# A change to a kernel

A Trainium2 kernel in raw Bass. Each change is traced through the code before it is run; then its result is given, and at the end why.

## The inputs

From the reference program:

~~~python
kernel_name = 'mk_seq_preln_d4_jaxref_r8_9cc96e'
~~~

The reference program's inputs, by name, type and shape:

~~~text
L0_attn_x: float32 [1, 1024, 256]
L0_attn_qn_g: float32 [256]
L0_attn_qn_b: float32 [256]
L0_attn_kvn_g: float32 [256]
L0_attn_kvn_b: float32 [256]
L0_attn_Wq: float32 [256, 256]
L0_attn_bq: float32 [256]
L0_attn_Wkv: float32 [256, 512]
L0_attn_bkv: float32 [512]
L0_attn_Wo: float32 [256, 256]
L0_attn_bo: float32 [256]
L0_attn_ln_g: float32 [16]
L0_attn_ln_b: float32 [16]
L0_ffn_W1: float32 [1024, 256]
L0_ffn_W2: float32 [256, 1024]
L0_ffn_W3: float32 [1024, 256]
L1_attn_WQ_w: float32 [256, 256]
L1_attn_WQ_b: float32 [256]
L1_attn_WK_w: float32 [256, 256]
L1_attn_WK_b: float32 [256]
L1_attn_WV_w: float32 [256, 256]
L1_attn_WV_b: float32 [256]
L1_attn_WO_w: float32 [256, 256]
L1_attn_WO_b: float32 [256]
L1_ffn_w_gate: float32 [256, 1024]
L1_ffn_w_up: float32 [256, 1024]
L1_ffn_w_down: float32 [1024, 256]
L2_attn_W: float32 [512, 256]
L2_attn_b: float32 [512]
L2_ffn_gate_w: float32 [256, 8]
L2_ffn_w_gate_up: float32 [8, 256, 1024]
L2_ffn_w_down: float32 [8, 512, 256]
L2_ffn_shared_gate_up: float32 [256, 1024]
L2_ffn_shared_down: float32 [512, 256]
L3_attn_wq: float32 [256, 256]
L3_attn_wk: float32 [256, 256]
L3_attn_wv: float32 [256, 256]
L3_attn_wo: float32 [256, 256]
L3_ffn_w_gate_up: float32 [2048, 256]
L3_ffn_w_proj: float32 [256, 1024]
~~~

## The kernel

This version passes the check below. Parts that the changes do not touch are left out, as marked.

~~~python
from contextlib import ExitStack
import numpy as np
import concourse.bass as bass
from concourse import mybir
P = 128
N = 1024
D = 256
T = N // P
KD = D // P
H = 1024
HEADS = 16
HD = D // HEADS
# ... lines 13 to 17 left out
CH = 512
NC = N // CH
E = 8
# ... lines 21 to 26 left out
AX = mybir.AxisListType
class Chain:
    def __init__(self, eng, sem):
        self.eng, self.sem, self.n, self.base = eng, sem, 0, 0
    def step(self, ins):
        self.n += 1
        ins.then_inc(self.sem, 1)
        self.eng.wait_ge(self.sem, self.base + self.n)
# ... lines 35 to 39 left out
    steps = [(k, b, a) for k in range(KD) for b, a in (SPLIT if n == 2 else ((0, 0),))]
    return [step + (i == 0, i == len(steps) - 1) for i, step in enumerate(steps)]
def weight_parts(pool, raw, parts, ready, chain_sem):
    pool.wait_ge(*ready)
    pool.tensor_copy(parts[0][:], raw).then_inc(chain_sem, 1)
    pool.wait_ge(chain_sem, 1)
    pool.tensor_tensor(parts[1][:], raw, parts[0][:].bitcast(F32), ALU.subtract)
def sem(nc, own, name):
    own.append(nc.alloc_semaphore(name=name))
    return own[-1]
# ... lines 50 to 52 left out
        own = []
# ... lines 54 to 61 left out
def norm_stage(nc, ctx, m, tag, rotary_norm=None, parts=False, side_work=None, loads=(), ident_ready=None,
               scales_ready=None, second_half=None, keep=None):
# ... lines 64 to 70 left out
        def sb(name, shape, dt=F32):
            return tmp.enter_context(nc.sbuf_tensor(tag + name, shape, dt))
        xn = sb("xn", [P, T, D]) if keep is None else keep
# ... lines 74 to 80 left out
        ps = tmp.enter_context(nc.psum_tensor(tag + "ps", [P, 8, CH], F32))
        block = tmp.enter_context(nc.Block())
        PAIRS = T // 2
# ... lines 84 to 179 left out
        def _(sp):
            for dst, src, s in loads:
                sp.dma_start(dst, src, allow_slow_non_contiguous=True).then_inc(s, 16)
        if side_work is not None:
            @block.gpsimd
            def _(pool):
                side_work(pool)
# ... lines 187 to 204 left out
    mm, z_s, table, turned, centred, squared, var_s, std_s, norm_s, vec, first = (sem(nc, own, "rot" + x) for x in names)
# ... lines 206 to 209 left out
        def sb(name, shape, dt=F32):
            return tmp.enter_context(nc.sbuf_tensor("rot" + name, shape, dt))
        raw = sb("raw", [P, T, NH2, HD])
# ... lines 213 to 217 left out
        ps = tmp.enter_context(nc.psum_tensor("rotps", [P, T, CH], F32))
        block = tmp.enter_context(nc.Block())
# ... lines 220 to 225 left out
        def wide(a, c):
            return stat(a, c).unsqueeze(2).to_broadcast([P, CT * NH2, HD])
# ... lines 228 to 233 left out
        def _(pe):
            pe.wait_ge(*w_ready)
            for t in range(T):
                for part, x in enumerate((xq, xk)):
                    for k in range(KD):
                        ins = pe.matmul(ps[:, t, part * D:part * D + D], x[:, k, t * P:t * P + P],
                                        w[:, k, part * D:part * D + D], start=(k == 0), stop=(k == KD - 1))
                ins.then_inc(mm, 1)
# ... lines 242 to 293 left out
        def _(pool):
            pool.wait_ge(table, 4)
            for c in range(1, CHUNKS):
                pool.wait_ge(z_s, c + 1)
                pool.tensor_tensor(pairs(cross, c, 0), pairs(raw, c, 1), table_of(sn, c, 0), ALU.mult).then_inc(turned, 1)
                pool.tensor_tensor(pairs(cross, c, 1), pairs(raw, c, 0), table_of(sn, c, 1), ALU.mult).then_inc(turned, 1)
                pool.tensor_tensor(chunk(z, c), chunk(raw, c), table_of(cc, c), ALU.mult).then_inc(turned, 1)
        @block.scalar
        def _(act):
            for i in range(CHUNKS + 1):
                if i < CHUNKS:
                    act.wait_ge(centred, i + 1)
                    act.activation(heads(cross, i), heads(z, i), ACT.Square).then_inc(squared, 1)
                if i > 0:
                    act.wait_ge(var_s, i)
                    act.activation(stat(sd, i - 1), stat(var, i - 1), ACT.Sqrt, bias=m.eps5[:], scale=1.0 / HD)\
                       .then_inc(std_s, 1)
# ... lines 311 to 313 left out
        src = m.scratch[w, part, g * GH * HD:(g + 1) * GH * HD, :].rearrange("(h d) n -> d h n", d=HD)
# ... lines 315 to 317 left out
def split_stage(nc, own, m, tag, v_all, xs, ws, v_bias, w_ready, bias, scale=None, z=None):
    names = ("_full", "_whole", "_high", "_rest", "_mid", "_low", "_v_full")
    full, whole_s, high, rest_s, mid, low, v_full = (sem(nc, own, tag + x) for x in names)
    UNITS = [(f, w, c) for f in range(KD) for w in range(2) for c in range(NC)]
    with ExitStack() as tmp:
        parts = m.parts.rearrange("p (w f i n) -> p w f i n", w=2, f=KD, i=3)
        whole, rest = (tmp.enter_context(nc.sbuf_tensor(tag + n, [P, 2, CH], F32)) for n in ("whole", "rest"))
        ps = tmp.enter_context(nc.psum_tensor(tag + "ps", [P, len(UNITS), CH], F32))
        block = tmp.enter_context(nc.Block())
# ... lines 327 to 376 left out
        def _(pool):
            for u in range(len(UNITS)):
                pool.wait_ge(mid, u + 1)
                pool.tensor_tensor(part(u, 2), rest[:, u % 2, :], part(u, 1), ALU.subtract).then_inc(low, 1)
        @block.sync
        def _(sp):
            def write(n):
                f, w = n // 2, n % 2
                sp.wait_ge(low, (n + 1) * NC)
                dst = m.scratch[w, :, f * P:f * P + P, :].rearrange("i p n -> p i n")
# ... lines 387 to 402 left out
def interleave(lead=1.05):
# ... lines 404 to 411 left out
        last = max(u for u in range(NEXP) if PER_HEAD * (j + 1) - 1 in chunks[u])
# ... lines 413 to 416 left out
def attention_stage(nc, ctx, m, tag, v_all, oT):
# ... lines 418 to 426 left out
    with ExitStack() as tmp:
        def sb(name, shape, dt=F32):
            return tmp.enter_context(nc.sbuf_tensor(tag + name, shape, dt))
        def pb(name, shape, dt=F32):
            return tmp.enter_context(nc.psum_tensor(tag + name, shape, dt))
        probs = sb("probs", [P, NP, CH])
        vg = sb("vg", [P, T, GH, 32])
        mx = sb("mx", [P, T, 2])
# ... lines 435 to 441 left out
        block = tmp.enter_context(nc.Block())
# ... lines 443 to 446 left out
        def _(pe):
# ... lines 448 to 466 left out
            def scores(g, u, first, last):
# ... lines 468 to 473 left out
                elif not (first and u < TB):
                    behind = TB if u < TB else banks
# ... lines 476 to 557 left out
        def _(pool):
            for g in range(GROUPS):
                for kt in range(T):
                    if g > 0:
                        pool.wait_ge(pv_done, (g - 1) * NST + STEPS.index((NC - 1, kt)) + 1)
                    pool.tensor_copy(vg[:, kt, :, :], v_all[:, g, kt, :, :]).then_inc(v_ready, 1)
# ... lines 564 to 589 left out
        def _(sp):
            for n in range(2, 4):
                sp.wait_ge(m.written[n], 16)
            for g in range(1, GROUPS):
                sp.wait_ge(m.stacked, g * STACK_SIGNALS)
                for w in range(2):
                    read_stack(sp, m, g, w)
@stage
def out_stage(nc, ctx, m, tag, w, w_ready, bias, oT=None, att=None, turned=None):
    names = ("_tr1", "_norm", "_tr2", "_aT", "_mm", "_res", "_rz", "_had_mm", "_had_b", "_had_v", "_biased")
    tr1, norm, tr2, aT_s, mm, res, rzs, had_mm, had_b, had_v, biased = (sem(nc, ctx, tag + x) for x in names)
    with ExitStack() as tmp:
        def sb(name, shape, dt=F32):
            return tmp.enter_context(nc.sbuf_tensor(tag + name, shape, dt))
# ... lines 604 to 612 left out
        block = tmp.enter_context(nc.Block())
        @block.tensor
        def _(pe):
            def first(t):
# ... lines 617 to 654 left out
        def _(act):
            if turned is not None:
                for i in range(4):
                    act.wait_ge(had_mm, i + 1)
                    act.activation(b1[:, 2 * i:2 * i + 2, :], ps_h[:, i % 2], ACT.Copy, scale=1.0 / 32).then_inc(had_b, 1)
            for t in range(T):
                act.wait_ge(tr2, t + 1)
                if t >= 2:
                    act.wait_ge(mm, t - 1)
                act.activation(aT[:, t % 2, :], ps2[:, t % 2, 0:D], ACT.Copy).then_inc(aT_s, 1)
        @block.vector
        def _(dve):
            def normalise(t):
# ... lines 668 to 671 left out
                dve.reciprocal(rz[:, t % 2, :, :], heads[:, :, HD:HD + 1]).then_inc(rzs, 1)
                dve.wait_ge(rzs, t + 1)
                dve.tensor_tensor(a_tm[:, t % 2, :].rearrange("p (h d) -> p h d", d=HD), heads[:, :, 0:HD],
                                  rz[:, t % 2, :, :].to_broadcast([P, HEADS, HD]), ALU.mult).then_inc(norm, 1)
# ... lines 676 to 682 left out
            def butterflies(level):
# ... lines 684 to 691 left out
                dve.tensor_tensor(bv[:, :, 1, :], av[:, :, 0, :], av[:, :, 1, :], ALU.subtract).then_inc(had_v, 1)
            for i in range(T + 2):
                if i < T and att is None:
                    normalise(i)
                if turned is not None and i in (2, 4, 6):
                    butterflies(i // 2 - 1)
                if i >= 2:
# ... lines 699 to 740 stand in the diff
        ids_f = sb("ids_f", [P, NB])
        ids_i = sb("ids_i", [P, NB], mybir.dt.int32)
        slot_f = sb("slot_f", [P, 2, T])
# ... lines 744 to 751 stand in the diff
        index = m.index.unsqueeze(1).to_broadcast([P, T, E])
        @block.tensor
# ... lines 754 to 769 stand in the diff
                    ins = pe.matmul(ps_count, m.all_ones[:], sel[:, t, :], start=(t == 0), stop=(t == T - 1))
                pe.matmul(ps_rank, m.before[:], sel[:], start=True, stop=False, skip_group_check=True)
                for t in range(T - 1):
# ... lines 773 to 775 left out
                ins.then_inc(ranks, 1)
            def gate_up(u):
                kind, a, f = UNITS[u]
                if kind == "block":
                    pe.wait_ge(xe, a + 1)
                    if a == 0:
                        pe.wait_ge(*raws_ready)
# ... lines 783 to 794 left out
            def turn_x(b):
                pe.wait_ge(got[b % XS], 16 * (b // XS + 1))
                if b >= 1:
                    pe.wait_ge(xe, b)
                for k in range(KD):
                    ins = pe.transpose(ps[:, 7, k * BS:k * BS + BS], x_in[:, b % XS, k * P:k * P + P], m.ident[:])
                ins.then_inc(xt, 1)
            def turn_h(u):
# ... lines 803 to 815 stand in the diff
                    pe.wait_ge(ye, b)
                for f in range(FT):
                    w = dn_raw[:, bass.ds(expert[b], 1), f, :].rearrange("p a n -> p (a n)")
                    ins = pe.matmul(ps[:, 6, 0:D], hT[:, b % 2, f, :], w, start=(f == 0), stop=(f == FT - 1))
                ins.then_inc(yd, 1)
# ... lines 821 to 834 stand in the diff
            for u, (kind, a, f) in enumerate(UNITS):
                if u == B0:
                    pe.wait_ge(ids, 1)
                    for b in range(NB):
                        expert[b] = pe.value_load(ids_i[0:1, b:b + 1], min_val=0, max_val=E - 1)
# ... lines 840 to 915 stand in the diff
                                         m.steps[:, 0:T].unsqueeze(1).to_broadcast([P, E, T]), ALU.is_gt))
# ... lines 917 to 925 stand in the diff
                                         ends[:].unsqueeze(1).to_broadcast([P, NB, E]), ALU.is_ge))
# ... lines 927 to 933 stand in the diff
                ins.then_inc(added, 1)
# ... lines 935 to 1001 stand in the diff
    names = ("_gu", "_sg", "_h", "_hp", "_down", "_added", "_sq", "_acc", "_sum", "_rms", "_inv", "_hi", "_whi", "_wlo")
    gu, sgs, hs, hp, down, added, sqs, acc_s, sum_s, rms, inv, hi, whi, wlo = (sem(nc, ctx, tag + x) for x in names)
    U = NC * ft
    W = ft * P
    TC = CH // P
# ... lines 1007 to 1010 left out
    with ExitStack() as tmp:
        def sb(name, shape, dt=F32):
            return tmp.enter_context(nc.sbuf_tensor(tag + name, shape, dt))
# ... lines 1014 to 1024 left out
        block = tmp.enter_context(nc.Block())
# ... lines 1026 to 1136 left out
        def _(dve):
# ... lines 1138 to 1145 left out
            def add(base, p, c):
# ... lines 1147 to 1151 left out
                for t in range(TC):
                    xt = m.x[:, c * TC + t, :]
# ... lines 1154 to 1201 left out
            def _(pool):
                for n in range(U):
                    pool.wait_ge(sqs, n + 1)
                    to = acc[:, n // ft, :]
                    if n % ft == 0:
                        ins = pool.tensor_copy(to, sq[:, n % 2, :])
                    else:
                        pool.wait_ge(acc_s, n)
                        ins = pool.tensor_tensor(to, to, sq[:, n % 2, :], ALU.add)
                    ins.then_inc(acc_s, 1)
        if loads is not None:
            @block.sync
            def _(sp):
                loads(sp, wlo)
        if out is not None:
            @block.sync
            def _(sp):
                for c in range(NC):
                    sp.wait_ge(added, c + 1)
                    dst = out[0][c * CH:c * CH + CH, :].rearrange("(t p) d -> p t d", p=P)
                    sp.dma_start(dst, m.x[:, c * TC:(c + 1) * TC, :]).then_inc(out[1], 16)
                sp.wait_ge(out[1], 16 * NC)
        if side_work is not None:
            @block.gpsimd
            def _(pool):
                side_work(pool)
@stage
def sparse_ffn_stage(nc, ctx, m, tag, raw, parts, ready):
    names = ("_gu", "_sg", "_h", "_cast", "_keep", "_down", "_added", "_abs", "_cmp", "_cnt", "_whi", "_wlo", "_sel")
    gu, sgs, hs, cast, keep, down, added, abss, cmps, cnt_s, whi, wlo, sel = (sem(nc, ctx, tag + x) for x in names)
    TC = CH // P
    NB = H // P // 4
    NU = NC * NB
    with ExitStack() as tmp:
        def sb(name, shape, dt=F32):
            return tmp.enter_context(nc.sbuf_tensor(tag + name, shape, dt))
# ... lines 1238 to 1246 left out
        block = tmp.enter_context(nc.Block())
        PAIRS = {(0, 1): 0, (0, 2): 1, (1, 2): 3, (0, 3): 2, (1, 3): 4, (2, 3): 5}
# ... lines 1249 to 1319 left out
        def _(dve):
# ... lines 1321 to 1327 left out
            def add(c):
                dve.wait_ge(down, (c + 1) * NB)
                for t in range(TC):
                    xt = m.x[:, c * TC + t, :]
# ... lines 1332 to 1339 left out
            def count(b):
                dve.wait_ge(cmps, b + 1)
                steps = (((0, x(0, 1), x(0, 2), ALU.add), (1, x(1, 2), x(1, 3), ALU.add),
# ... lines 1343 to 1350 left out
            def select_one(b, j):
                op, v = ((ALU.is_ge, 2.0), (ALU.is_gt, 0.0), (ALU.is_gt, -1.0), (ALU.is_lt, 2.0))[j]
                dve.wait_ge(cnt_s, 8 * b + 4 + j + 1)
                dve.scalar_tensor_tensor(out=h[:, b % 2, j, :], in0=cnt[:, j, :], scalar=v,
                                         in1=h[:, b % 2, j, :], op0=op, op1=ALU.mult).then_inc(sel, 1)
            def low_one(b, j):
                dve.wait_ge(cast, 4 * b + j + 1)
                dve.tensor_tensor(hpart[:, 1, j, :], h[:, b % 2, j, :], hpart[:, 0, j, :].bitcast(F32),
                                  ALU.subtract).then_inc(keep, 1)
# ... lines 1360 to 1367 left out
            for b in range(NU):
                for j, work in enumerate((compare, count, select, low_part)):
                    n = b * 4 + j
                    dve.wait_ge(sgs, n + 1)
                    if j == 0 and b >= 2:
                        dve.wait_ge(keep, 4 * b - 4)
                    dve.tensor_tensor(h[:, b % 2, j, :], sg[:, n % 2, :], ps_u[:, n % 2, :], ALU.mult).then_inc(hs, 1)
# ... lines 1375 to 1382 left out
            for j in range(5):
                if j < 4:
                    select_one(NU - 1, j)
                if j > 0:
# ... lines 1387 to 1393 stand in the diff
        hid = tmp.enter_context(nc.sbuf_tensor("rec_hid", [P, KD, N], F32))
        ps = tmp.enter_context(nc.psum_tensor("rec_ps", [P, 8, CH], F32))
        block = tmp.enter_context(nc.Block())
        ORDER = [(f, c) for f in (0, 2, 1, 3) for c in range(NC)]
# ... lines 1398 to 1412 left out
                        ins.then_inc(tr, 1)
        @block.scalar
        def _(act):
            for n, (f, c) in enumerate(ORDER):
# ... lines 1417 to 1422 stand in the diff
                dve.wait_ge(ga, 4 * k + 4)
                dve.tensor_tensor_scan(hid[:, k, :], gv[:, k, :], gv[:, 2 + k, :], 0.0, ALU.mult, ALU.add)\
                   .then_inc(sc, 1)
            for k in range(KD):
                for half in range(2):
                    dve.wait_ge(tr, 2 * k + half + 1)
                    xt = m.x[:, 4 * half:4 * half + 4, k * P:k * P + P]
                    dve.tensor_tensor(xt, ps[:, 2 * k + half, :].rearrange("p (t d) -> p t d", t=4), xt, ALU.add)
@stage
def single_key_stage(nc, own, m, w, w_ready, att, blocks):
    names = ("mm", "ready", "chain", "ex", "used", "turned", "copied", "k_copied")
    mm, ready, chain, ex, used, turned, copied, k_copied = (sem(nc, own, "one_" + x) for x in names)
    RING = 3
    with ExitStack() as tmp:
        def sb(name, shape):
            return tmp.enter_context(nc.sbuf_tensor("one_" + name, shape, F32))
        s, mx, pr = (sb(n, [P, T, HEADS]) for n in ("s", "mx", "pr"))
        ps = tmp.enter_context(nc.psum_tensor("one_qkv", [P, RING, 2, CH], F32))
        ps_b = tmp.enter_context(nc.psum_tensor("one_blocks", [P, 2, N], BF16))
        block = tmp.enter_context(nc.Block())
        def bank(n):
            dst = blocks[n][1]
# ... lines 1445 to 1451 left out
        def _(pe):
            pe.wait_ge(*w_ready)
            for t in range(T):
                if t >= RING:
                    pe.wait_ge(used, t - RING + 1)
# ... lines 1457 to 1505 left out
class Ternary:
    G = 64
    def __init__(self, nc, stack, ctx, raw, w, ready):
        self.raw, self.w, self.ready = raw, w, ready
        self.size = TERN // PIECES
        self.done = ctx.enter_context(nc.semaphore("tern_done"))
        NG = self.size // self.G
        def sb(name, shape, dt):
            return stack.enter_context(nc.sbuf_tensor(name, shape, dt))
        self.a, self.b = (sb(n, [P, NG, self.G], BF16) for n in ("tern_a", "tern_b"))
        self.total, self.limit = (sb(n, [P, NG, 1], F32) for n in ("tern_total", "tern_limit"))
        self.scale = sb("tern_scale", [P, NG, 1], BF16)
    def step(self, dve, piece, n):
        NG, G = self.size // self.G, self.G
        groups = lambda t: t[:, piece * self.size:(piece + 1) * self.size].rearrange("p (g e) -> p g e", e=G)
        wide = lambda v: v[:].to_broadcast([P, NG, G])
        bits = lambda t: t.bitcast(mybir.dt.uint16)
        w = groups(self.w)
        before = piece * (TERN_STEPS + 1) + n
# ... lines 1525 to 1532 left out
        elif n == 2:
            after(0)
            dve.tensor_scalar(self.scale[:], self.total[:], 1.0 / G, 1e-8, ALU.mult, ALU.max).then_inc(self.done, 1)
            dve.scalar_tensor_tensor(out=self.a[:], in0=w, scalar=-1.0, in1=w, op0=ALU.mult, op1=ALU.max)
            after(1)
            dve.tensor_scalar(self.limit[:], self.scale[:], 257.0 / 512.0, None, ALU.mult).then_inc(self.done, 1)
        elif n == 3:
            after(1)
            dve.tensor_tensor(self.b[:], self.a[:], wide(self.limit), ALU.is_gt).then_inc(self.done, 1)
        elif n == 4:
            after(1)
            dve.tensor_tensor(self.a[:], self.b[:], wide(self.scale), ALU.mult).then_inc(self.done, 1)
# ... lines 1545 to 1548 left out
        elif n == 6:
            after(1)
            dve.tensor_tensor(self.a[:], self.b[:], w, ALU.subtract).then_inc(self.done, 1)
# ... lines 1552 to 1554 left out
def build(nc, ap, out):
    with ExitStack() as ctx:
        m = Mem()
        def sb(name, shape, dt=F32, stack=ctx):
            return stack.enter_context(nc.sbuf_tensor(name, shape, dt))
        m.x = sb("x", [P, T, D])
        m.ident = sb("ident", [P, P])
        m.identb = sb("identb", [P, P], BF16)
        m.above = sb("above", [P, P], BF16)
        m.had = sb("had", [P, P])
        m.ones = sb("ones", [P, 1])
        m.eps5 = sb("eps5", [P, 1])
# ... lines 1567 to 1572 stand in the diff
        s = {n: ctx.enter_context(nc.semaphore("load_" + n)) for n in
             ("x", "x_rest", "consts", "l0", "wa0", "a", "l1", "wa1", "a1", "wa2", "b", "zeroed", "experts", "wa3", "raw", "out")}
        made = {n: ctx.enter_context(nc.semaphore("made_" + n)) for n in ("wp1", "wp2")}
        m.consts_ready = (s["consts"], 16 * 5)
        rows = lambda a: a.rearrange("(k p) n -> p k n", p=P)
        wide = lambda a: a.partition_broadcast(P)
        column = lambda a: a.rearrange("(k p) -> p k", p=P)
        I = H // 2
        def on(name, loads):
            return [(dst, src, s[name]) for dst, src in loads]
        def attn_weights(dst, ws):
            return [(dst[:, :, i * D:i * D + D], rows(ap[w])) for i, w in enumerate(ws)]
        def ffn_buffers(stack, tag, width, raw=True, parts=2):
# ... lines 1586 to 1599 left out
        def stack_buffers(stack, layer):
            m.stacks = [sb(n + layer, [P, GROUPS, GH, N], BF16, stack=stack) for n in ("qs", "ks")]
            m.parts = sb("parts" + layer, [P, 2 * KD * 3 * N], BF16, stack=stack)[:]
            m.scratch = nc.dram_tensor("scratch" + layer, [2, 3, D, N], BF16, kind="Internal").ap()
# ... lines 1604 to 1606 left out
        def attention(stack, layer, v_all, wa, ready, bias, turned=None):
# ... lines 1608 to 1610 left out
        with ExitStack() as ffn0:
            raw0 = tuple(sb(n, sh, stack=ffn0) for n, sh in (("raw0_gu", [P, KD, 2 * H]), ("raw0_dn", [P, H // P, D])))
            with ExitStack() as l1w:
                wa1 = sb("wa1", [P, KD, 4 * D], stack=l1w)
                with ExitStack() as l0:
# ... lines 1616 to 1623 left out
                    first = on("consts", [(m.ident[:], ap["c_ident"]), (above32[:], ap["c_above"])])
# ... lines 1625 to 1638 left out
                    with nc.Block() as block:
                        @block.sync
                        def _(sp):
                            for half, n in enumerate(("x", "x_rest")):
                                tiles = slice(half * T // 2, (half + 1) * T // 2)
                                sp.dma_start(m.x[:, tiles, :], ap["x"].rearrange("(t p) d -> p t d", p=P)[:, tiles, :])\
                                  .then_inc(s[n], 16)
                        @block.vector
                        def _(dve):
                            dve.memset(m.ones[:], 1.0)
                            dve.memset(m.ones_row[:], 1.0)
                            dve.memset(m.eps5[:], 1e-5)
                            dve.memset(m.epsf[:], float(np.finfo(np.float32).eps))
                            dve.wait_ge(s["x"], 16)
# ... lines 1653 to 1670 left out
                with ExitStack() as tmp:
                    _, parts = ffn_buffers(tmp, "f0", H, raw=False)
# ... lines 1673 to 1681 left out
                loads = on("l1", [(l1b[:, i * D:i * D + D], wide(ap["L1_attn_W%s_b" % n])) for i, n in ((2, "V"), (3, "O"))]
# ... lines 1683 to 1687 left out
                               side_work=lambda pool: pad_values(pool, v_all))
                    split_stage(nc, ctx, m, "s1", v_all, m.xp, wp1, l1b[:, 2 * D:3 * D], (s["l1"], 64), qk_bias)
                attention(l1, "1", v_all, wa1, (s["wa1"], 64), l1b[:, 3 * D:4 * D])
# ... lines 1691 to 1744 stand in the diff
            for k in range(KD):
                for r in range(0, 2 * H // P, 8):
                    blocks.append(([tern[0][:, r + i, k * P:k * P + P] for i in range(8)],
# ... lines 1748 to 1761 left out
def host_arrays(inputs):
# ... lines 1763 to 1770 left out
    for to, of in (("W1T", "L0_ffn_W1"), ("W3T", "L0_ffn_W3"), ("W2T", "L0_ffn_W2"), ("WQT", "L1_attn_WQ_w"),
                   ("WKT", "L1_attn_WK_w"), ("WVT", "L1_attn_WV_w"), ("WOT", "L1_attn_WO_w"), ("L2WT", "L2_attn_W"),
                   ("L3QT", "L3_attn_wq"), ("L3KT", "L3_attn_wk"), ("L3VT", "L3_attn_wv"), ("L3OT", "L3_attn_wo")):
# ... lines 1774 to 1778 left out
    for n in ("ln_g", "ln_b"):
        a[n + "_rows"] = np.repeat(np.tile(i["L0_attn_" + n], P // HD)[:, None], 2 * KD, axis=1)
# ... lines 1781 to 1785 left out
    freqs = np.arange(0, HD, 2, dtype=np.float32) / np.float32(HD) * np.log(np.float32(30000.0))
    ang = (np.arange(N, dtype=np.float32)[:, None] * freqs[None, :].astype(np.float32)).astype(np.float64)
    co, si = np.cos(ang), np.sin(ang)
# ... lines 1789 to 1794 stand in the diff
    import concourse.bacc as bacc
    from concourse.bass_utils import run_bass_kernel_spmd
    arrays = host_arrays(inputs)
# ... lines 1798 to 1805 left out
~~~

## The check

Each version is built for the chip and then run in the instruction-level simulator with its race detector on. The run must end, and the outputs must be finite and agree with the reference within bounds. A version can fail by a data race, a semaphore race, a deadlock, NaN or inf, wrong values, a read of memory that it has not written, or a refusal by the build. The simulator fills memory that was never written with NaN and refuses most reads of bytes that still belong to an earlier tile. The race detector takes semaphore waits and drains, with what follows from them, as order. Queue order serves between TensorE's matmuls and transposes, except in the row-tile case below; on another engine it does not order a compute instruction's write after an earlier compute instruction's read, whatever the distance. It also counts as data races, when nothing orders them, two engines on one PSUM bank and 32-partition quadrant, reads included; two matmuls from different row tiles of one tiling mode into one bank and quadrant; and two Pool instructions in which different Q7 cores both read or both write the same 16 partitions, the cores being counted from each operand's start partition. A wait on an engine's compute instruction covers its earlier compute instructions. Most reads of SBUF or PSUM bytes last written under another tensor's name are refused, padding included.

## Change 1, to the kernel above

~~~diff
--- before.py
+++ after.py
@@ -699,42 +699,43 @@
                     add(i - 2)
 BS = 128
 NB = 23
+ROW = D + 2
+DEST, WEIGHT = D, D + 1
 @stage
-def moe_stage(nc, own, m, tag, sh, raws, tern, sh_ready, raws_ready, xs, ys, zeroed):
-    names = ("_logits", "_rows", "_turned", "_ex", "_route", "_picked", "_ranks", "_slots", "_placed", "_ids",
+def moe_stage(nc, own, m, tag, sh, raws, tern, sh_ready, raws_ready, xs, ys, zeroed, tern_loads):
+    names = ("_logits", "_ex", "_route", "_picked", "_ranks", "_slots", "_copied", "_placed", "_ids",
              "_gu", "_sg", "_h", "_used", "_added", "_xt", "_xe", "_ht", "_he", "_y", "_ye", "_sums")
-    (logits, rows_s, turned, ex, route, picked, ranks, slots, placed, ids,
+    (logits, ex, route, picked, ranks, slots, copied, placed, ids,
      gu, sgs, hs, used, added, xt, xe, ht, he, yd, ye, sums) = (sem(nc, own, tag + x) for x in names)
     I = H // 2
     FT = I // P
     TC = CH // P
-    UNITS = [("shared", 0, f) for f in range(FT)] + [("block", b, 0) for b in range(NB)] + \
-            [("shared", 1, f) for f in range(FT)]
-    B0 = FT
-    B1 = FT + NB
-    XS, YS = 4, 3
+    UNITS = [("shared", c, f) for c in range(NC) for f in range(FT)] + [("block", b, 0) for b in range(NB)]
+    B0 = NC * FT
+    LAST = len(UNITS)
+    XS, YS = 8, 4
     PAIRS = T // 2
     got = [sem(nc, own, tag + "_got%d" % i) for i in range(XS)]
-    outs = [sem(nc, own, tag + "_out%d" % i) for i in range(YS)]
+    sent = [sem(nc, own, tag + "_sent%d" % i) for i in range(YS)]
     back = [sem(nc, own, tag + "_back%d" % i) for i in range(PAIRS)]
     gu_raw, dn_raw = raws
+    xn = m.xn
     with ExitStack() as tmp:
         def sb(name, shape, dt=F32):
             return tmp.enter_context(nc.sbuf_tensor(tag + name, shape, dt))
         sg = sb("sg", [P, 2, CH])
         h = sb("h", [P, 2, CH])
-        hT = sb("hT", [P, 2, FT, BS])
-        x_in = sb("x_in", [P, XS, D])
+        hT = m.xT[:, 0, :].rearrange("p (i f n) -> p i f n", i=2, f=FT)
+        x_in = sb("x_in", [P, XS, ROW])
         xT_b = sb("xT_b", [P, 2, KD, BS])
-        y = sb("y", [P, YS, D])
+        y = m.xT[:, 1, :].rearrange("p (i d) -> p i d", i=YS)
         y_back = gu_raw[:, 0:2].rearrange("p e k n -> p (e k n)").rearrange("p (i t d) -> p i t d", i=2, t=T)
-        rows = sb("rows", [E, N])
-        lg, eq, sel32 = (sb(n, [P, T, E]) for n in ("lg", "eq", "sel32"))
+        lg, eq, at = (sb(n, [P, T, E]) for n in ("lg", "eq", "at"))
         one = sb("one", [P, 2, T, E])
         where = sb("where", [P, 2, T, E])
         sel = sb("sel", [P, T, E], BF16)
         top = sb("top", [P, 2, T, 1])
-        mx, sm, ix = (sb(n, [P, T, 1]) for n in ("mx", "sm", "ix"))
+        ix, lead, odds, total = (sb(n, [P, T, 1]) for n in ("ix", "lead", "odds", "total"))
         over = sb("over", [P, E, T])
         blocks_of, ends, starts = (sb(n, [P, E]) for n in ("blocks_of", "ends", "starts"))
         past = sb("past", [P, NB, E])
@@ -744,8 +745,7 @@
         slot_i = sb("slot_i", [P, 2, T], mybir.dt.int32)
         ps = tmp.enter_context(nc.psum_tensor(tag + "ps", [P, 8, CH], F32))
         ps_o = ps[:, 4:6, :].rearrange("p b (t d) -> p (b t) d", d=D)
-        ps_rows = ps[:, 6:8, :].rearrange("p b n -> p (b n)")
-        ps_turned = ps[:, 6, 0:T * E].rearrange("p (t e) -> p t e", e=E)
+        ps_lg = ps[:, 6, 0:T * E].rearrange("p (t e) -> p t e", e=E)
         ps_rank = ps[:, 7, 0:T * E].rearrange("p (t e) -> p t e", e=E)
         ps_count = ps[:, 6, T * E:T * E + E]
         block = tmp.enter_context(nc.Block())
@@ -754,16 +754,11 @@
         def _(pe):
             def router_products():
                 pe.wait_ge(*m.gate_ready)
-                for c in range(NC):
+                for t in range(T):
                     for k in range(KD):
-                        ins = pe.matmul(ps_rows[0:E, c * CH:c * CH + CH], m.gate_w[:, k, :],
-                                        m.xT[:, k, c * CH:c * CH + CH], start=(k == 0), stop=(k == KD - 1))
+                        ins = pe.matmul(ps_lg[:, t, :], m.xT[:, k, t * P:t * P + P], m.gate_w[:, k, :],
+                                        start=(k == 0), stop=(k == KD - 1))
                 ins.then_inc(logits, 1)
-            def router_turn():
-                pe.wait_ge(rows_s, 1)
-                for t in range(T):
-                    ins = pe.transpose(ps_turned[:, t, :], rows[:, t * P:t * P + P], m.ident[0:E, 0:E])
-                ins.then_inc(turned, 1)
             def count():
                 pe.wait_ge(picked, 1)
                 for t in range(T):
@@ -803,13 +798,12 @@
                 b = UNITS[u][1]
                 pe.wait_ge(hs, u + 1)
                 if b < 2:
-                    pe.wait_ge(added, 1)
+                    pe.wait_ge(added, NC)
                 else:
                     pe.wait_ge(he, b - 1)
                 for f in range(FT):
                     ins = pe.transpose(ps[:, 4 + b % 2, f * BS:f * BS + BS], h[:, u % 2, f * P:f * P + P], m.ident[:])
                 ins.then_inc(used, 1)
-                ht_of[b] = u + 1
             def down(b):
                 pe.wait_ge(he, b + 1)
                 if b >= 1:
@@ -821,14 +815,13 @@
             def shared_down(u):
                 _, c, f = UNITS[u]
                 pe.wait_ge(hs, u + 1)
-                if c == 1 and f == 0:
-                    pe.wait_ge(he, NB)
+                if c > 0 and f == 0:
+                    pe.wait_ge(added, c)
                 for t in range(TC):
                     ins = pe.matmul(ps_o[:, t, :], h[:, u % 2, t * P:t * P + P], sh[1][:, f, :],
                                     start=(f == 0 and t % 2 == 0), stop=(f == FT - 1 and t % 2 == 1),
                                     skip_group_check=True)
                 ins.then_inc(used, 1)
-            ht_of = {}
             expert = {}
             router_products()
             pe.wait_ge(*sh_ready)
@@ -840,76 +833,70 @@
                     turn_x(0)
                 gate_up(u)
                 if u == 0:
-                    router_turn()
-                if u == 2:
                     count()
-                if B0 <= u < B1 - 1:
+                if B0 <= u < LAST - 1:
                     turn_x(a + 1)
                 if u > 0:
                     if UNITS[u - 1][0] == "shared":
                         shared_down(u - 1)
                     else:
                         turn_h(u - 1)
-                if B0 + 2 <= u < B1 + 2:
+                if u >= B0 + 2:
                     down(u - 2 - B0)
-            shared_down(len(UNITS) - 1)
+            turn_h(LAST - 1)
+            down(NB - 2)
+            down(NB - 1)
         @block.scalar
         def _(act):
-            act.wait_ge(logits, 1)
-            act.activation(rows[:], ps_rows[0:E, :], ACT.Copy).then_inc(rows_s, 1)
+            def x_part(b):
+                act.wait_ge(xt, b + 1)
+                act.activation(xT_b[:, b % 2], ps[:, 7, 0:KD * BS].rearrange("p (k n) -> p k n", k=KD), ACT.Copy)\
+                   .then_inc(xe, 1)
+            def h_part(b):
+                act.wait_ge(used, B0 + b + 1)
+                if b >= 2:
+                    act.wait_ge(yd, b - 1)
+                act.activation(hT[:, b % 2].rearrange("p f n -> p (f n)"), ps[:, 4 + b % 2, :], ACT.Copy).then_inc(he, 1)
+            act.activation(xn[:, 1, :, 0:D], xn[:, 0, :, 0:D], ACT.Copy).then_inc(copied, 1)
+            act.wait_ge(ex, 1)
+            act.activation(odds[:], lead[:], ACT.Exp).then_inc(ex, 1)
             for u, (kind, a, f) in enumerate(UNITS):
                 if u == B0:
-                    act.wait_ge(xt, 1)
-                    act.activation(xT_b[:, 0], ps[:, 7, 0:KD * BS].rearrange("p (k n) -> p k n", k=KD), ACT.Copy)\
-                       .then_inc(xe, 1)
+                    x_part(0)
                 act.wait_ge(gu, u + 1)
                 if u >= 2:
                     act.wait_ge(hs, u - 1)
                 act.activation(sg[:, u % 2, :], ps[:, u % 2, :], ACT.Silu).then_inc(sgs, 1)
-                if u == 0:
-                    act.wait_ge(ex, 1)
-                    act.activation(lg[:], lg[:], ACT.Exp).then_inc(ex, 1)
-                if B0 <= u < B1 - 1:
-                    b = a + 1
-                    act.wait_ge(xt, b + 1)
-                    act.activation(xT_b[:, b % 2], ps[:, 7, 0:KD * BS].rearrange("p (k n) -> p k n", k=KD), ACT.Copy)\
-                       .then_inc(xe, 1)
-                if B0 + 1 <= u < B1 + 1:
-                    b = u - 1 - B0
-                    act.wait_ge(used, u)
-                    if b >= 2:
-                        act.wait_ge(yd, b - 1)
-                    act.activation(hT[:, b % 2].rearrange("p f n -> p (f n)"), ps[:, 4 + b % 2, :], ACT.Copy).then_inc(he, 1)
+                if B0 <= u < LAST - 1:
+                    x_part(a + 1)
+                if u > B0:
+                    h_part(a - 1)
+            h_part(NB - 1)
         @block.vector
         def _(dve):
             c = Chain(dve, route)
             def wide(a):
                 return a[:].to_broadcast([P, T, E])
-            def probabilities():
-                dve.wait_ge(turned, 1)
-                c.step(dve.tensor_reduce(mx[:, :, 0], ps_turned, AX.X, ALU.max))
-                dve.tensor_tensor(lg[:], ps_turned, wide(mx), ALU.subtract).then_inc(ex, 1)
-            def choose(i):
+            def choose(i, rows):
                 peak, mask = top[:, i], one[:, i]
-                c.step(dve.tensor_reduce(peak[:, :, 0], lg[:], AX.X, ALU.max))
-                c.step(dve.tensor_tensor(eq[:], lg[:], peak.to_broadcast([P, T, E]), ALU.is_ge))
+                c.step(dve.tensor_reduce(peak[:, :, 0], rows, AX.X, ALU.max))
+                if i == 1:
+                    dve.tensor_tensor(lead[:], top[:, 1], top[:, 0], ALU.subtract).then_inc(ex, 1)
+                c.step(dve.tensor_tensor(eq[:], rows, peak.to_broadcast([P, T, E]), ALU.is_ge))
                 c.step(dve.tensor_tensor(eq[:], eq[:], index, ALU.mult))
                 c.step(dve.tensor_reduce(ix[:, :, 0], eq[:], AX.X, ALU.min))
                 c.step(dve.tensor_tensor(mask, index, wide(ix), ALU.is_equal))
-                if i == 0:
-                    c.step(dve.scalar_tensor_tensor(out=lg[:], in0=mask, scalar=-2.0, in1=lg[:], op0=ALU.mult, op1=ALU.add))
             def choices():
+                dve.wait_ge(logits, 1)
+                choose(0, ps_lg)
+                c.step(dve.scalar_tensor_tensor(out=lg[:], in0=one[:, 0], scalar=-3.0e38, in1=ps_lg, op0=ALU.mult, op1=ALU.add))
+                choose(1, lg[:])
+                dve.tensor_tensor(sel[:], one[:, 0], one[:, 1], ALU.add).then_inc(picked, 1)
                 dve.wait_ge(ex, 2)
-                c.step(dve.tensor_reduce(sm[:, :, 0], lg[:], AX.X, ALU.add))
-                c.step(dve.reciprocal(sm[:], sm[:]))
-                c.step(dve.tensor_tensor(lg[:], lg[:], wide(sm), ALU.mult))
-                choose(0)
-                choose(1)
-                dve.tensor_tensor(sel[:], one[:, 0], one[:, 1], ALU.add).then_inc(picked, 1)
-            def weights():
-                c.step(dve.tensor_tensor(sm[:], top[:, 0], top[:, 1], ALU.add))
-                c.step(dve.reciprocal(sm[:], sm[:]))
-                c.step(dve.tensor_tensor(top[:], top[:], sm[:].unsqueeze(1).to_broadcast([P, 2, T, 1]), ALU.mult))
+                c.step(dve.tensor_scalar(total[:], odds[:], 1.0, None, ALU.add))
+                c.step(dve.reciprocal(top[:, 0], total[:]))
+                dve.tensor_copy(xn[:, 0, :, WEIGHT:WEIGHT + 1], top[:, 0]).then_inc(slots, 1)
+                dve.tensor_tensor(xn[:, 1, :, WEIGHT:WEIGHT + 1], odds[:], top[:, 0], ALU.mult).then_inc(slots, 1)
             def places():
                 dve.wait_ge(ranks, 1)
                 c.step(dve.tensor_tensor(over[:], ps_count.unsqueeze(2).to_broadcast([P, E, T]),
@@ -917,9 +904,9 @@
                 c.step(dve.tensor_reduce(blocks_of[:], over[:], AX.X, ALU.add))
                 c.step(dve.tensor_tensor_scan(ends[:], m.steps[:, T:T + E], blocks_of[:], 0.0, ALU.mult, ALU.add))
                 c.step(dve.tensor_tensor(starts[:], ends[:], blocks_of[:], ALU.subtract))
-                c.step(dve.scalar_tensor_tensor(out=sel32[:], in0=starts[:].unsqueeze(1).to_broadcast([P, T, E]),
+                c.step(dve.scalar_tensor_tensor(out=at[:], in0=starts[:].unsqueeze(1).to_broadcast([P, T, E]),
                                                 scalar=float(BS), in1=ps_rank, op0=ALU.mult, op1=ALU.add))
-                c.step(dve.tensor_tensor(where[:], one[:], sel32[:].unsqueeze(1).to_broadcast([P, 2, T, E]), ALU.mult))
+                c.step(dve.tensor_tensor(where[:], one[:], at[:].unsqueeze(1).to_broadcast([P, 2, T, E]), ALU.mult))
                 c.step(dve.tensor_reduce(slot_f[:], where[:], AX.X, ALU.add))
                 dve.tensor_copy(slot_i[:], slot_f[:]).then_inc(slots, 1)
                 c.step(dve.tensor_tensor(past[:], m.steps[:, T + E:T + E + NB].unsqueeze(2).to_broadcast([P, NB, E]),
@@ -927,7 +914,7 @@
                 c.step(dve.tensor_reduce(ids_f[:], past[:], AX.X, ALU.add))
                 dve.tensor_scalar(ids_i[:], ids_f[:], float(E - 1), None, ALU.min).then_inc(ids, 1)
             def add_shared(half):
-                dve.wait_ge(used, FT if half == 0 else len(UNITS))
+                dve.wait_ge(used, FT * (half + 1))
                 for t in range(TC):
                     i = half * TC + t
                     ins = dve.tensor_tensor(m.x[:, i, :], ps_o[:, t, :], m.x[:, i, :], ALU.add)
@@ -935,67 +922,69 @@
             def y_out(b):
                 dve.wait_ge(yd, b + 1)
                 if b >= YS:
-                    dve.wait_ge(outs[b % YS], 16 * (b // YS))
-                dve.tensor_copy(y[:, b % YS, :], ps[:, 6, 0:D]).then_inc(ye, 1)
+                    dve.wait_ge(sent[b % YS], 16 * (b // YS))
+                dve.tensor_scalar(y[:, b % YS, :], ps[:, 6, 0:D], x_in[:, b % XS, WEIGHT:WEIGHT + 1], None, ALU.mult)\
+                   .then_inc(ye, 1)
             steps = 0
-            probabilities()
+            dve.wait_ge(*m.gate_ready)
+            dve.tensor_copy(xn[:, :, :, DEST].bitcast(mybir.dt.int32), m.dest[:]).then_inc(slots, 1)
+            choices()
+            places()
             for u, (kind, a, f) in enumerate(UNITS):
                 dve.wait_ge(sgs, u + 1)
                 if u >= 2:
                     dve.wait_ge(used, u - 1)
                 dve.tensor_tensor(h[:, u % 2, :], sg[:, u % 2, :], ps[:, 2 + u % 2, :], ALU.mult).then_inc(hs, 1)
-                if u == 0:
-                    choices()
-                if u == 2:
-                    places()
-                    weights()
-                if u == B0:
-                    add_shared(0)
-                if B0 + 2 <= u < B1 + 2:
+                if u in (FT, 2 * FT):
+                    add_shared(u // FT - 1)
+                if u >= B0 + 2:
                     y_out(u - 2 - B0)
                 for _ in range(3 if B0 < u else 0):
                     if steps < PIECES * TERN_STEPS:
                         tern.step(dve, steps // TERN_STEPS, steps % TERN_STEPS)
                         steps += 1
-            add_shared(1)
-            dve.wait_ge(added, 2)
+            y_out(NB - 2)
+            y_out(NB - 1)
+            dve.wait_ge(added, NC)
             for q in range(PAIRS):
-                dve.wait_ge(back[q], 16 * 4)
+                dve.wait_ge(back[q], 32)
                 for i in range(2):
-                    for t in (2 * q, 2 * q + 1):
-                        if i == 1:
-                            dve.wait_ge(sums, t + 1)
-                        ins = dve.scalar_tensor_tensor(out=m.x[:, t, :], in0=y_back[:, i, t, :], scalar=top[:, i, t, :],
-                                                       in1=m.x[:, t, :], op0=ALU.mult, op1=ALU.add)
-                        if i == 0:
-                            ins.then_inc(sums, 1)
+                    if i == 1:
+                        dve.wait_ge(sums, q + 1)
+                    tiles = slice(2 * q, 2 * q + 2)
+                    ins = dve.tensor_tensor(m.x[:, tiles, :], y_back[:, i, tiles, :], m.x[:, tiles, :], ALU.add)
+                    if i == 0:
+                        ins.then_inc(sums, 1)
         @block.sync
         def _(sp):
-            for b in range(NB + 3):
-                if b == 0:
-                    sp.wait_ge(placed, 16 * 2 * T)
-                if b < NB:
-                    if b >= XS:
-                        sp.wait_ge(xt, b - XS + 1)
-                    sp.dma_start(x_in[:, b % XS, :], xs[b * BS:b * BS + BS, :]).then_inc(got[b % XS], 16)
-                if b >= 3:
-                    sp.wait_ge(ye, b - 2)
-                    sp.dma_start(ys[(b - 3) * BS:(b - 2) * BS, :], y[:, (b - 3) % YS, :]).then_inc(outs[(b - 3) % YS], 16)
+            for dst, src, s in tern_loads:
+                sp.dma_start(dst, src).then_inc(s, 16)
+            sp.wait_ge(placed, 16 * 2 * T)
+            for b in range(NB):
+                if b >= XS:
+                    sp.wait_ge(sent[b % YS], 16 * ((b - XS) // YS + 1))
+                sp.dma_start(x_in[:, b % XS, :], xs[b * BS:b * BS + BS, :]).then_inc(got[b % XS], 16)
+            for i in range(YS):
+                sp.wait_ge(sent[i], 16 * ((NB - i + YS - 1) // YS))
+            by_tile = ys[0:2 * N, :].rearrange("(i t p) d -> p i t d", i=2, p=P)
+            for q in range(PAIRS):
+                tiles = slice(2 * q, 2 * q + 2)
+                for i in range(2):
+                    sp.dma_start(y_back[:, i, tiles, :], by_tile[:, i, tiles, :]).then_inc(back[q], 16)
         @block.gpsimd
         def _(pool):
             pool.wait_ge(*zeroed)
-            pool.wait_ge(slots, 1)
+            pool.wait_ge(copied, 1)
+            pool.wait_ge(slots, 4)
             for t in range(T):
                 for i in range(2):
                     pool.indirect_dma_start(xs[:, :], bass.IndirectOffsetOnAxis(ap=slot_i[:, i, t:t + 1], axis=0),
-                                            m.xn[:, t, :], None).then_inc(placed, 16)
-            for i in range(YS):
-                pool.wait_ge(outs[i], 16 * ((NB - i + YS - 1) // YS))
-            for t in range(T):
-                for i in range(2):
-                    pool.indirect_dma_start(y_back[:, i, t, :], None, ys[:, :],
-                                            bass.IndirectOffsetOnAxis(ap=slot_i[:, i, t:t + 1], axis=0))\
-                        .then_inc(back[t // 2], 16)
+                                            xn[:, i, t, :], None).then_inc(placed, 16)
+            for b in range(NB):
+                pool.wait_ge(ye, b + 1)
+                dest = x_in[:, b % XS, DEST:DEST + 1].bitcast(mybir.dt.int32)
+                pool.indirect_dma_start(ys[:, :], bass.IndirectOffsetOnAxis(ap=dest, axis=0), y[:, b % YS, :], None)\
+                    .then_inc(sent[b % YS], 16)
 @stage
 def ffn_stage(nc, ctx, m, tag, ft, raw, parts, ready, sets=1, scale=None, sums=False, loads=None, side_work=None, routed=False,
               out=None, ternary=None):
@@ -1387,7 +1376,7 @@
                     low_one(NU - 1, j - 1)
             add(NC - 1)
 @stage
-def recurrence_stage(nc, ctx, m, w):
+def recurrence_stage(nc, ctx, m, w, loads):
     mm, ga, sc, tr = (sem(nc, ctx, "rec_" + n) for n in ("mm", "ga", "sc", "tr"))
     with ExitStack() as tmp:
         gv = tmp.enter_context(nc.sbuf_tensor("rec_gv", [P, 4, N], F32))
@@ -1417,6 +1406,10 @@
                 act.wait_ge(mm, n + 1)
                 act.activation(gv[:, f, c * CH:c * CH + CH], ps[:, n, :], ACT.Sigmoid if f < 2 else ACT.Tanh,
                                bias=m.l2b[:, f:f + 1]).then_inc(ga, 1)
+        @block.sync
+        def _(sp):
+            for dst, src, s in loads:
+                sp.dma_start(dst, src).then_inc(s, 16)
         @block.vector
         def _(dve):
             for k in range(KD):
@@ -1567,6 +1560,8 @@
         m.ones_row = sb("ones_row", [MP, P], BF16)
         m.epsf = sb("epsf", [P, 1])
         index = sb("index", [P, E])
+        xs = nc.dram_tensor("slots_in", [NB * BS, ROW], F32, kind="Internal").ap()
+        ys = nc.dram_tensor("rows_out", [2 * N + NB * BS, D], F32, kind="Internal").ap()
         m.index = index[:]
         m.gate_w = sb("gate_w", [P, KD, E])
         m.l2b = sb("l2b", [P, 4])
@@ -1691,54 +1686,53 @@
             with ExitStack() as tmp:
                 _, parts = ffn_buffers(tmp, "f1", H, raw=False)
                 m.xp = x_parts(tmp, "x3")
-                norm_stage(nc, ctx, m, "n3", parts=True)
+                norm_stage(nc, ctx, m, "n3", parts=True, loads=on("zeroed", [
+                    (xs[:, 0:D].rearrange("(b p) d -> p b d", p=P), ap["c_empty"].unsqueeze(1).to_broadcast([P, NB, D])),
+                    (xs[:, D:ROW], ap["c_nowhere"])]))
                 sparse_ffn_stage(nc, ctx, m, "f1", raw0, parts, (s["a1"], 48))
         tern_all = sb("tern", [P, TERN], BF16)
         tern = [tern_all[:, 0:2 * H * KD].rearrange("p (r d) -> p r d", d=D),
                 tern_all[:, 2 * H * KD:].rearrange("p (k h) -> p k h", h=H)]
-        xs, ys = (nc.dram_tensor(n, [NB * BS, D], F32, kind="Internal").ap() for n in ("slots_in", "slots_out"))
         with ExitStack() as moe:
             gu_raw = sb("gu_raw", [P, E, KD, 2 * I], stack=moe)
             dn_raw = sb("dn_raw", [P, E, I // P, D], stack=moe)
             shared = (sb("shared_gu", [P, KD, 2 * I], stack=moe), sb("shared_dn", [P, I // P, D], stack=moe))
-            zero = sb("zero", [P, D], stack=moe)
             m.steps = sb("steps", [P, T + E + NB], stack=moe)
+            m.dest = sb("dest", [P, 2, T], mybir.dt.int32, stack=moe)
             before32 = sb("before32", [P, P], stack=moe)
             m.before, m.all_ones = (sb(n, [P, P], BF16, moe) for n in ("before", "all_ones"))
             gue = ap["L2_ffn_w_gate_up"].rearrange("e (k p) n -> p e k n", p=P)
             dne = ap["L2_ffn_w_down"].rearrange("e (k p) n -> p e k n", p=P)
-            m.gate_ready = (s["wa2"], 16 * 5)
+            m.gate_ready = (s["wa2"], 16 * 6)
+            def expert_loads(first, behind):
+                return sum((on("experts", [(gu_raw[:, e], gue[:, e]), (dn_raw[:, e], dne[:, e])])
+                            for e in range(first, behind)), [])
             with ExitStack() as rec:
                 wa2 = sb("wa2", [P, KD, 2 * D], stack=rec)
                 loads = on("wa2", [(wa2[:], rows(ap["L2WT"])), (m.l2b[:], column(ap["L2_attn_b"])),
                                    (m.gate_w[:], rows(ap["L2_ffn_gate_w"])), (before32[:], ap["c_before"]),
-                                   (m.steps[:], wide(ap["c_steps"]))])
+                                   (m.steps[:], wide(ap["c_steps"])), (m.dest[:], ap["c_dest"])])
                 loads += on("b", [(shared[0][:], rows(ap["L2_ffn_shared_gate_up"])),
                                   (shared[1][:], rows(ap["L2_ffn_shared_down"]))])
-                loads += on("zeroed", [(xs.rearrange("(b p) d -> p b d", p=P), zero[:].unsqueeze(1).to_broadcast([P, NB, D]))])
-                for e in range(E):
-                    loads += on("experts", [(gu_raw[:, e], gue[:, e]), (dn_raw[:, e], dne[:, e])])
+                loads += expert_loads(0, 3)
                 m.xp = x_parts(rec, "x4")
                 wp2 = weight_buffers(rec, "wp2", 2 * D)
                 def prepare(pool):
-                    weight_parts(pool, wa2[:], wp2, (s["wa2"], 16 * 5), made["wp2"])
+                    weight_parts(pool, wa2[:], wp2, (s["wa2"], 16 * 6), made["wp2"])
                     pool.tensor_copy(m.before[:], before32[:])
                     pool.memset(m.all_ones[:], 1.0)
-                with nc.Block() as block:
-                    @block.vector
-                    def _(dve):
-                        dve.memset(zero[:], 0.0)
                 norm_stage(nc, ctx, m, "n4", parts=True, loads=loads, side_work=prepare)
-                recurrence_stage(nc, ctx, m, wp2)
+                recurrence_stage(nc, ctx, m, wp2, loads=expert_loads(3, 6))
             m.xT = sb("xT5", [P, KD, N], stack=moe)
-            m.xn = sb("xn5", [P, T, D], stack=moe)
+            m.xn = sb("xn5", [P, 2, T, ROW], stack=moe)
             t_raw = sb("traw", [P, TERN], stack=moe)
-            norm_stage(nc, ctx, m, "n5", keep=m.xn, loads=on("raw", [
+            norm_stage(nc, ctx, m, "n5", keep=m.xn[:, 0, :, 0:D], loads=expert_loads(6, 8))
+            ternary = Ternary(nc, moe, ctx, t_raw, tern_all, (s["raw"], 32))
+            tern_loads = on("raw", [
                 (t_raw[:, 0:2 * H * KD].rearrange("p (r d) -> p r d", d=D), rows(ap["L3_ffn_w_gate_up"])),
-                (t_raw[:, 2 * H * KD:].rearrange("p (k h) -> p k h", h=H), rows(ap["L3_ffn_w_proj"]))]))
-            ternary = Ternary(nc, moe, ctx, t_raw, tern_all, (s["raw"], 32))
+                (t_raw[:, 2 * H * KD:].rearrange("p (k h) -> p k h", h=H), rows(ap["L3_ffn_w_proj"]))])
             moe_stage(nc, ctx, m, "f2", shared, (gu_raw, dn_raw), ternary, (s["b"], 32), (s["experts"], 16 * 2 * E),
-                      xs, ys, (s["zeroed"], 16))
+                      xs, ys, (s["zeroed"], 32), tern_loads)
         with ExitStack() as last:
             _, parts = ffn_buffers(last, "f3", H, raw=False, parts=1)
             blocks = []
@@ -1789,6 +1783,10 @@
     a["c_cossin"] = np.concatenate([co, co, -si, si], axis=1).astype(np.float32)
     a["c_index"] = np.arange(-E, 0).astype(np.float32)
     a["c_before"] = (r[:, None] < r[None, :]).astype(np.float32)
+    a["c_empty"] = np.zeros((P, D), dtype=np.float32)
+    a["c_nowhere"] = np.zeros((NB * BS, ROW - D), dtype=np.float32)
+    a["c_nowhere"].view(np.int32)[:, 0] = 2 * N + np.arange(NB * BS)
+    a["c_dest"] = (r[:, None, None] + N * np.arange(2)[None, :, None] + P * np.arange(T)[None, None, :]).astype(np.int32)
     a["c_steps"] = np.concatenate([np.arange(0, N, BS), np.ones(E), np.arange(NB)]).astype(np.float32)
     return {k: np.ascontiguousarray(v) for k, v in a.items()}
 def kernel(**inputs):
~~~

### Trace

1. Hunks, in order.
- Header: `ROW = 258`, `DEST = 256`, `WEIGHT = 257`; new semaphores `copied`, `sent`; `UNITS` is 8 shared units then 23 blocks, `B0 = 8`, `LAST = 31`; `XS, YS = 8, 4`; `hT`, `y` become views of `m.xT[:, 0]`, `m.xT[:, 1]`.
- PSUM: `ps_lg` in bank 6, columns 0:64, written by matmuls.
- PE: `count()` at u = 0; waits on `added`; tail `turn_h`, `down`.
- ACT: copy of `xn`, Exp of `lead`.
- DVE: routing on logits, `DEST`/`WEIGHT` columns, scaled `y_out`.
- SP/Pool: ternary loads, scatter into `ys`, plain loads into `y_back`.
- `recurrence_stage`: sync block with loads.
- `build`, host: `xs`, `ys` shapes, zeroing in n3, `m.dest`, `zero` removed, expert loads spread.

2. Space. Bytes added per partition: `xn5` 8192 to 16512 (+8320); `x_in` 4096 to 8256 (+4160); `dest` +64; `lead`, `odds`, `total` against `mx`, `sm` +32. Removed: `hT` 4096, `y` 3072, `rows` 4096, `zero` 1024, together 12288. Net growth is about 290 bytes. The total cannot be formed, since several buffers are left out.

3. Counts. `wa2` has 6 loads, waited at 96 in both places. `experts`: (3 + 3 + 2) × 2 × 16 = 256 = `16 * 2 * E`. `zeroed`: 2 loads, 32. `raw`: 2 loads, 32. `slots`: `DEST` copy, two `WEIGHT` writes, `slot_i`, so 4, all from DVE. `back[q]`: two DMAs, waited at the full 32. The `c_nowhere` load has 8-byte rows, 2944 over 16 engines, issued with `allow_slow_non_contiguous=True`.

4. Router in bank 6. Does `start=(k == 0)` for tile t harm tile t−1? The Trainium skill, "PSUM — Partial Sum Buffer", states that such a matmul clears bits and leaves data. Each group ends before the next begins, so tile t−1 keeps its values. DVE reads after `logits`. Its last read of `ps_lg` is the masked `scalar_tensor_tensor`, before `picked`; `count()` writes `ps_count` only behind `pe.wait_ge(picked, 1)`. The mask −3.0e38 plus a small logit stays finite. `lead` ≤ 0, so `odds` lies in (0, 1], and 1/(1+odds), odds/(1+odds) equal the renormalised softmax pair.

5. Semaphore `ex`. DVE raises it to 1 with `lead`, ACT waits for 1 and raises it to 2, DVE waits for 2; each wait has one possible source. `top[:, 0]` is overwritten by `reciprocal` after `ex` = 2, which follows the `lead` read. The first `WEIGHT` copy follows a `c.step` wait on that reciprocal.

6. Circular wait at the start? PE: router, `gate_up(0)`, wait `picked`. DVE: `choices()` needs `logits` and ACT's Exp, which stands before every Silu and needs only `ex` = 1. `places()` needs `ranks` from `count()`. Both arrive before DVE's unit loop starts.

7. `xn` columns. ACT writes copy 1, columns 0:256; DVE writes 256 and 257 of both copies: disjoint bytes. Pool waits `copied` 1 and `slots` 4 before scattering whole rows. The int32 pattern in `DEST` moves only by int32 copy and DMA, and values below 4992 are no NaN pattern. The body of `norm_stage` that uses the strided `keep` is left out.

8. Shared units. Reusing `ps_o` for c = 1: `shared_down(4)` at PE u = 5 waits `added` ≥ 1; `add_shared(0)` at DVE u = 4 needs `used` ≥ 4, given at PE u = 4. `add_shared(1)` at DVE u = 8 needs `used` ≥ 8, from `shared_down(7)` at PE u = 8. `turn_h(8)` at u = 9 writes bank 4 behind `added` ≥ 2. `h_part(0)` waits `used` ≥ 9, raised by that call; the last waits 31.

9. Aliases of `m.xT`. PE last reads it in `gate_up(7)` (body left out; it raises `gu`). `h_part(0)` comes after `act.wait_ge(gu, 10)`. `y_out(0)` waits `yd` ≥ 1, a later PE instruction. Same tensor name, written before read. `hT[b % 2]` reuse waits `yd` ≥ b − 1; `y` slot reuse waits `sent[b % 4]`: b = 4 waits `sent[0]` 16, b = 22 waits `sent[2]` 80, block 18's scatter.

10. `x_in` ring. Load b overwrites block b − 8, read by `turn_x`, `y_out` and the scatter's index. b = 8 waits `sent[0]` ≥ 16; b = 12, 32 (block 4); b = 22, `sent[2]` ≥ 64 (block 14). That scatter follows `ye`, `yd`, and hence `turn_x`. Reads by DVE and Pool follow the load through `got`, PE, `yd`, `ye`.

11. Can a later scatter on the same semaphore meet that wait? SP waits `sent[0]` ≥ 16 for block 0, while scatter 4 adds to it without depending on that wait. Scatter 4 needs `ye` ≥ 5, and `y_out(4)` waits `sent[0]` ≥ 16. Increments on `sent[i]` are therefore serial, and value 16 is reached by scatter 0 alone before scatter 4 starts. SP may pass late, seeing 32, which still implies scatter 0. `got[b % 8]` is reloaded only after PE's wait on the earlier value.

12. Steady-state cycle? `turn_x(b)` at u = b + 7 needs load b, scatter b − 8, `y_out(b − 8)` at DVE u = b + 2: five units earlier. Tail: `down(21)`, `down(22)` pair with `y_out(21)`, `y_out(22)`; `he` reaches 23.

13. Banks 6 and 7. `down(0)` and `turn_x(0)` overwrite `ps_count`, `ps_rank`; `pe.wait_ge(ids, 1)` at u = 8 covers DVE's reads in `places()`. `down(b)` waits `ye` ≥ b.

14. `ys`. Real rows go to i·1024 + t·128 + p, matching `c_dest` and `"(i t p) d -> p i t d"`. Empty slots go to 2048 + slot, at most 4991, inside 4992 rows; indices are unique within and across scatters. Empty rows carry weight 0 and zero inputs, so finite. Each of rows 0:2048 is written once; blocks needed are at most 16 + 7 = 23. SP waits 96, 96, 96, 80 (6, 6, 6, 5 blocks) before reading. Those waits also place the `y_back` writes after `down(22)`, hence after all reads of `gu_raw`.

15. Ternary. Call slots run from u = 9 to 30, 66 in all, against 78 before (u = 5 to 30). Does 66 cover `PIECES * TERN_STEPS`? Those constants are left out; the printed steps reach at least n = 6. `t_raw` loads come first on SP and depend on nothing in the stage.

16. Final adds. i = 0 follows `added` ≥ 2 and `back[q]`; i = 1 waits `sums` ≥ q + 1; pairs touch separate tiles.

17. Weighing. No printed line yields a fault. Open points are the SBUF margin, the ternary step count and the strided `keep`, none decidable from printed lines. The riskiest new access is the reload of `x_in` over the scatter's index and weight, closed by `sp.wait_ge(sent[b % YS], 16 * ((b - XS) // YS + 1))`. The forecast is a pass.

Verdict before the run: it passes the check (chance of passing: 66 in 100).

### Result

The version passed the check. It also gave the right result on a Trainium2 chip.

## Why change 1 passed

A near version failed with a data race:

~~~text
RaceCondition: Single-core race (core 0)
WRITE(rows_out) without proper synchronization with prior op WRITE(rows_out) that updates f2_sent3 to 16, but this WRITE only waited on f2_sent3 >= 0 since its last clear or decrement (4 increments before that are not counted). Both are SDMA packets (numbered per (queue, engine) ring, over the whole run, in the order their producers registered them): prior is packets on SWDGE queue 0 (qPoolDynamic) engines 0,1,2,3,4,5,6,7,8,9,10,11,12,13,14,15 (#19 on engine 0); current is packets on SWDGE queue 0 (qPoolDynamic) engines 8,9,10,11,12,13,14,15 (#21 on engine 0): the two DMAs spray these bytes ov [cut]
[cut]
~~~

From that version to this one (the hunks that bear on the fault; 2 others are left out):

~~~diff
--- before.py
+++ after.py
@@ -1562,5 +1562,5 @@
         index = sb("index", [P, E])
         xs = nc.dram_tensor("slots_in", [NB * BS, ROW], F32, kind="Internal").ap()
-        ys = nc.dram_tensor("rows_out", [1 + 2 * N, D], F32, kind="Internal").ap()
+        ys = nc.dram_tensor("rows_out", [2 * N + NB * BS, D], F32, kind="Internal").ap()
         m.index = index[:]
         m.gate_w = sb("gate_w", [P, KD, E])
@@ -1688,5 +1688,6 @@
                 m.xp = x_parts(tmp, "x3")
                 norm_stage(nc, ctx, m, "n3", parts=True, loads=on("zeroed", [
-                    (xs.rearrange("(b p) d -> p b d", p=P), ap["c_empty"].unsqueeze(1).to_broadcast([P, NB, ROW]))]))
+                    (xs[:, 0:D].rearrange("(b p) d -> p b d", p=P), ap["c_empty"].unsqueeze(1).to_broadcast([P, NB, D])),
+                    (xs[:, D:ROW], ap["c_nowhere"])]))
                 sparse_ffn_stage(nc, ctx, m, "f1", raw0, parts, (s["a1"], 48))
         tern_all = sb("tern", [P, TERN], BF16)
@@ -1783,6 +1784,8 @@
     a["c_index"] = np.arange(-E, 0).astype(np.float32)
     a["c_before"] = (r[:, None] < r[None, :]).astype(np.float32)
-    a["c_empty"] = np.zeros((P, ROW), dtype=np.float32)
-    a["c_dest"] = (1 + r[:, None, None] + N * np.arange(2)[None, :, None] + P * np.arange(T)[None, None, :]).astype(np.int32)
+    a["c_empty"] = np.zeros((P, D), dtype=np.float32)
+    a["c_nowhere"] = np.zeros((NB * BS, ROW - D), dtype=np.float32)
+    a["c_nowhere"].view(np.int32)[:, 0] = 2 * N + np.arange(NB * BS)
+    a["c_dest"] = (r[:, None, None] + N * np.arange(2)[None, :, None] + P * np.arange(T)[None, None, :]).astype(np.int32)
     a["c_steps"] = np.concatenate([np.arange(0, N, BS), np.ones(E), np.arange(NB)]).astype(np.float32)
     return {k: np.ascontiguousarray(v) for k, v in a.items()}
~~~

The weakest place is the scatter of each block into `ys`. Pool issues all 23 behind `pool.wait_ge(ye, b + 1)` alone, and of the scatters' semaphores `y_out(b)` waits, from b = 4 on, on `sent[b % YS]` alone, so neighbouring scatters can be in flight together. The Trainium skill, "DMA: Bandwidth & Descriptors", states that the same queue or engine does not order a DMA's write after an earlier DMA's write; only a wait on the completion semaphore does. The change holds because no two slots name the same row. Real slots take `c_dest`, rows 0 to 2047. Empty slots take `2 * N + np.arange(NB * BS)` from `c_nowhere`, rows 2048 to 4991, loaded by `(xs[:, D:ROW], ap["c_nowhere"])` and held by `[2 * N + NB * BS, D]`.

The near version zeroed all `ROW` columns of `xs`, so every empty slot carried `DEST` 0 and wrote row 0 of `rows_out`. Its message names two writes of `rows_out`. The prior one raises `f2_sent3` to 16, which is block 3's scatter. The later one, likely block 5's (#21 against #19), had waited only for `f2_sent3 >= 0`; `y_out(5)` waits on `sent[1]`. That spare row held no token's result; the near version's effect on a chip is not run.

The trace in hindsight. Step 14 decided it: "indices are unique within and across scatters", with empty slots at 2048 + slot, at most 4991. Steps 10 and 11 closed the `x_in` reload. Step 17 ranked that reload as riskiest, whereas the near version broke at the scatter destinations. Steps 2 (SBUF total), 7 (strided `keep`), 9 (body of `gate_up`) and 15 (`PIECES * TERN_STEPS`) rested on left-out lines. The result settles them: the build found space, and the outputs agreed with the reference with the strided `keep` and 66 call slots for the ternary steps.

To carry over. When a change scatters fixed-size blocks by an index carried in each row, work out the index of the padding rows as well. A destination of its own for each serves both inside one DMA and across DMAs that no semaphore wait separates.
